# A change to a kernel

A Trainium2 kernel in raw Bass. Each change is traced through the code before it is run; then its result is given, and at the end why.

## The inputs

From the reference program:

~~~python
kernel_name = 'mk_seq_preln_d2_jaxref_r8_522aa0'
~~~

The reference program's inputs, by name, type and shape:

~~~text
L0_attn_encodings: float32 [32, 256, 128]
L0_attn_attn_W: float32 [128, 384]
L0_attn_attn_b: float32 [384]
L0_attn_out_W: float32 [128, 128]
L0_attn_out_b: float32 [128]
L0_ffn_gate: float32 [128, 8]
L0_ffn_W1: float32 [8, 128, 256]
L0_ffn_b1: float32 [8, 256]
L0_ffn_W2: float32 [8, 256, 128]
L0_ffn_b2: float32 [8, 128]
L1_attn_qkv_w: float32 [128, 384]
L1_attn_qkv_b: float32 [384]
L1_attn_out_w: float32 [128, 128]
L1_attn_out_b: float32 [128]
L1_ffn_gate_kernel: float32 [128, 8]
L1_ffn_w0_kernel: float32 [8, 128, 256]
L1_ffn_w1_kernel: float32 [8, 128, 256]
L1_ffn_wo_kernel: float32 [8, 256, 128]
~~~

## The kernel

This version passes the check below. Parts that the changes do not touch are left out, as marked.

~~~python
from contextlib import ExitStack
import concourse.bass as bass
from concourse import mybir
ALU = mybir.AluOpType
ACT = mybir.ActivationFunctionType
AX = mybir.AxisListType
F32 = mybir.dt.float32
F32R = mybir.dt.float32r
BF16 = mybir.dt.bfloat16
U32 = mybir.dt.uint32
I32 = mybir.dt.int32
P = 128
D = 128
SEQ = 256
TILES = SEQ // P
HEADS = 16
HD = D // HEADS
GROUPS = 4
SLOTS = HEADS // GROUPS
EXPERTS = 8
HID = 256
CHUNKS = HID // P
# ... lines 23 to 27 left out
RING = 3
VG, VC = 137, 32
VW = GROUPS * VG
ATTN_SLOTS = 12
UNITS = 3 * GROUPS
PICKS = 2
# ... lines 34 to 42 stand in the diff
SPILL = EXPERTS * STRIDE
TURN_AT = ({(3, 4): 0, (3, 8): 1, (4, 1): 2, (4, 4): 3, (4, 7): 4, (4, 10): 5, (5, 1): 6, (5, 4): 7, (5, 7): 8, (5, 10): 9,
            (6, 1): 10, (6, 4): 11, (6, 7): 12, (6, 10): 13, (7, 3): 14, (7, 7): 15, (7, 10): 16},
           {(3, 5): 0, (3, 9): 1, (4, 5): 2, (4, 9): 3, (5, 5): 4, (5, 8): 5, (5, 11): 6, (6, 1): 7, (6, 3): 8, (6, 5): 9,
            (6, 7): 10, (6, 9): 11, (6, 11): 12, (7, 2): 13, (7, 5): 14, (7, 8): 15, (7, 11): 16})
LAST_STATIC = 17
class Batch:
    def __init__(self, least, loop, count, unroll=RING):
        self.exists = least >= 0 and least < count
        self.past = least >= count
        self.least = min(least, count - 1) if loop is None else least
        self.number = self.least if loop is None else loop * unroll + least
        self.ring = self.least % RING
        self.turn = self.least // RING if loop is None else loop * (unroll // RING) + least // RING
# ... lines 57 to 64 stand in the diff
        for slot in range(slots):
            work(lambda back, i=i: Batch(i - back, None, count, unroll), slot)
    with eng.Fori(0, (count - first) // unroll) as loop:
        for u in range(unroll):
            for slot in range(slots):
                work(lambda back, u=u: Batch(first + u - back, loop, count, unroll), slot)
    for i in range(count, count + deepest):
        for slot in range(slots):
            work(lambda back, i=i: Batch(i - back, None, count, unroll), slot)
            if also:
                also(i, slot)
def run(eng, count, blocks, last):
    for layer, (attention, prepare, table, feed_forward) in enumerate(blocks):
        turns = TURN_AT[layer]
        def with_attention(i, slot):
            step = i - count - layer
# ... lines 81 to 86 left out
            table(step, slot)
            if (step, slot) in turns:
                feed_forward(lambda back: Batch(turns[(step, slot)] - back, None, GRANULES, UNROLL), 0)
        def shifted(at, slot):
            attention(at, slot)
# ... lines 92 to 98 stand in the diff
    with ExitStack() as ctx:
        def sb(name, shape, dt=F32):
            return ctx.enter_context(nc.sbuf_tensor(name, shape, dt))
        def sem(name):
            return ctx.enter_context(nc.semaphore(name))
        X = sb("X", [P, BATCHES * TILES, D])
# ... lines 105 to 109 left out
        xn = sb("xn", [P, TILES, D])
# ... lines 111 to 147 left out
        x_row = sb("x_row", [P, RING, PICKS, TILES, ROW])
# ... lines 149 to 154 left out
        hot = sb("hot", [P, PICKS, TILES, EXPERTS], BF16)
        taken = sb("taken", [P, RING, 3, EXPERTS], BF16)
        place = sb("place", [P, PICKS, TILES, EXPERTS])
        expert_rows = sb("expert_rows", [P, TILES, EXPERTS], BF16)
        row_at = sb("row_at", [P, RING, PICKS, TILES], U32)
        odds = sb("odds", [P, TILES, 2])
        both_odds = sb("both_odds", [P, TILES])
# ... lines 162 to 175 stand in the diff
        z_flat = kz[:, :, :, :].rearrange("p a b c -> p (a b c)")
        p_flat = probs[:, :, :, :].rearrange("p a b c -> p (a b c)")
        d_flat = w_down[:, :, :, :].rearrange("p e c d -> p (e c d)")
        b_up_flat = b_up[:, :, :].rearrange("p e c -> p (e c)")
        def region(at, *shape):
# ... lines 181 to 183 left out
            names = "abc"[:len(shape)]
            return p_flat[:, at:at + n].rearrange("p (" + " ".join(names) + ") -> p " + " ".join(names), **{k: a for k, a in zip(names, shape)})
        xs = region(0, UNROLL, TILES, ROW)
        h_rows = region(3120, 2, TILES * HID)
        h_t = region(4144, 2, CHUNKS * SEQ)
        y_row = region(5168, RING, TILES, D)
# ... lines 190 to 205 stand in the diff
        def up_flat(k, part):
            return ((q_flat, s_flat), (k_flat, z_flat))[k][part]
        def up_w(k, part, e):
            return up_flat(k, part)[:, e * HID:(e + 1) * HID]
        def up_raw(k, e):
            return (raw_b if k else raw_up)[:, e, :]
        ps = ctx.enter_context(nc.psum_tensor("ps", [P, 8, 512], F32))
        BS, BT, BO, BA, BR = (0, 1, 6), (2, 3), 4, 5, 7
# ... lines 214 to 218 left out
        S = {n: sem("a_" + n) for n in names + ["r_ok"]}
        rnames = """shift_ok xn_ok t_ps rt_ok lg_ps lg_ok top_ok pick_ok pick_f_ok hot_ok taken_ok next_ok
            odds_ok sum_ok id_ok g_ok tail_ok pos_ps place_ok row_ok""".split()
        R = {n: sem("r_" + n) for n in rnames}
        fnames = "t_ps xh_ok xl_ok up_ps silu_ok h_ok ht_ps ht_ok y_ps raw_ok y_ok".split()
        F = {n: sem("f_" + n) for n in fnames}
        rows_sent = [sem(f"rows_sent{r}") for r in range(RING)]
        written = [sem(f"written{r}") for r in range(RING)]
# ... lines 227 to 233 stand in the diff
        x_first, x_rest = sem("x_first"), sem("x_rest")
        w_attn = [sem("w_attn0"), sem("w_attn1")]
        w_raw_in = [sem("w_raw_in0"), sem("w_raw_in1")]
        w_gate_in, w_ffn_in, w_split = sem("w_gate_in"), sem("w_ffn_in"), sem("w_split")
        up_in, up2_in, up_hi, up_split = sem("up_in"), sem("up2_in"), sem("up_hi"), sem("up_split")
        masks_ok, consts_dve, kz_ok = sem("masks_ok"), sem("consts_dve"), sem("kz_ok")
        kz_zero, causal_ok, no_floor = sem("kz_zero"), sem("causal_ok"), sem("no_floor")
        b_v_wide, b_v_ps, b_out_ok = sem("b_v_wide"), sem("b_v_ps"), sem("b_out_ok")
        dve_chain, pool_chain = sem("dve_chain"), sem("pool_chain")
        pool_passed, dve_passed, sp_passed = sem("pool_passed"), sem("dve_passed"), sem("sp_passed")
        stored = sem("stored")
        block = ctx.enter_context(nc.Block())
        def after(eng, s, b, per, count, base):
            if b.exists:
                eng.wait_ge(s, b.number * per + (base * per + count))
            elif b.past:
                eng.wait_ge(s, b.number * per + (base * per + per))
        STACK_DMAS = 3 * SLOTS + 3
        def stacks_done(eng, b, layer):
            if b.exists:
                eng.wait_ge(stacks_in[b.ring], (b.turn + (layer * TURNS[b.ring] + 1)) * (16 * STACK_DMAS))
        def after_norms(eng, s, first, second, layer):
            done = layer * (BATCHES + LAG) + 1
            if first.exists:
                eng.wait_ge(s, first.number + done)
            elif second.exists:
                eng.wait_ge(s, second.number + LAG + done)
            else:
                eng.wait_ge(s, first.number + done)
        def tiles(b):
            return X[:, bass.ds(b.number * TILES, TILES), :]
        def one_tile(b, t):
            return X[:, b.number * TILES + t, :]
        def v_view(r, kt, n):
            return v_pad[:, r, kt, :].rearrange("p (g x) -> p g x", g=GROUPS)[:, :, 0:SLOTS * VC]\
# ... lines 269 to 275 stand in the diff
        def xs_turn(b, layer):
            return b.sixth + layer * ((GRANULES - b.six + UNROLL - 1) // UNROLL)
        def granule_turn(b, layer):
            return b.turn + layer * (GRANULES // RING)
# ... lines 280 to 282 left out
        def _(sp):
            sp.dma_start(X[:, 0:FIRST * TILES, :], x_view[:, 0:FIRST * TILES, :]).then_inc(x_first, 16)
# ... lines 285 to 290 left out
            sp.dma_start(X[:, FIRST * TILES:, :], x_view[:, FIRST * TILES:, :]).then_inc(x_rest, 16)
# ... lines 292 to 295 left out
                sp.dma_start(dst[:, :, :], up.rearrange("e d h -> d e h")).then_inc(signal, 16)
            def load_down(layer):
                sp.dma_start(w_down[:, :, :, :], w["down"][layer].rearrange("e (c p) d -> p e c d", p=P)).then_inc(w_ffn_in, 16)
# ... lines 299 to 307 stand in the diff
            for layer in range(2):
                base = layer * BATCHES
                def step(at, slot):
                    b = at(0)
                    if layer and b.exists:
                        if b.least == 0:
                            for r in range(RING):
                                sp.wait_ge(written[r], 32 * (GRANULES // RING))
                        after(sp, combined, at(1), 1, 1, 0)
                        sp.sem_inc(sp_passed)
                        if b.least == 0:
                            sp.wait_ge(table_ok, 1)
                        for s in range(PICKS):
                            sp.dma_start(y_back[:, s, :, :], back_view[s][:, bass.ds(b.number * TILES, TILES), :]).then_inc(y_in, 16)
                    b = at(layer)
                    at_ring = at(RING + layer)
                    if b.exists:
# ... lines 325 to 328 left out
                        for part in (0, 1, 2):
# ... lines 330 to 334 left out
                            for c in range(SLOTS):
                                row = 32 * part + HD * c
                                dst = kz[row:row + HD, b.ring, :, :].rearrange("p (g c) t -> p g c t", c=SLOTS)[:, :, c, :]
                                sp.dma_start(dst.bitcast(F32), halves[32 * c:32 * c + 32, b.ring, 1 + 2 * (part == 2), :].bitcast(F32))\
                                  .then_inc(stacks_in[b.ring], 16)
                pipeline(sp, BATCHES, 4 + layer, 1, step)
                sp.wait_ge(S["pv_ok"], BATCHES * GROUPS * (layer + 1))
                if layer:
                    sp.dma_start(raw_b, w["up"][1][1].rearrange("e d h -> d e h")).then_inc(up2_in, 16)
# ... lines 344 to 350 stand in the diff
                        back = at(UNROLL)
                        if layer == 0 and b.least == 4:
                            sp.wait_ge(up_split, EXPERTS)
                            sp.dma_start(b_down, w["b2"].rearrange("e d -> (e d)").partition_broadcast(P)).then_inc(b_in, 16)
# ... lines 355 to 360 stand in the diff
                            sp.sem_inc(sp_passed)
                            after(sp, F["t_ps"], back, 1, 1, layer * GRANULES)
# ... lines 363 to 369 stand in the diff
                    sp.wait_ge(F["y_ps"], GRANULES)
                    load_down(1)
            for r in range(RING):
                sp.wait_ge(written[r], 2 * 32 * (GRANULES // RING))
            sp.wait_ge(F["y_ps"], 2 * GRANULES)
            sp.wait_ge(F["y_ok"], 2 * GRANULES)
# ... lines 376 to 380 left out
            for b in range(0, BATCHES, 4):
                sp.wait_ge(last_ok, b // 4 + 1)
                sp.dma_start(out_view[:, b * TILES:(b + 4) * TILES, :], X[:, b * TILES:(b + 4) * TILES, :]).then_inc(stored, 16)
            sp.wait_ge(stored, 16 * (BATCHES // 4))
        @block.gpsimd
        def _(pool):
            done = [0]
            def link(ins):
                done[0] += 1
                ins.then_inc(pool_chain, 1)
                pool.wait_ge(pool_chain, done[0])
            nc.gpsimd.memset(minus_half[:, :, :], -0.5)
            link(nc.gpsimd.memset(ident[:, :], 0.0))
            nc.gpsimd.affine_select(out=ident[:, :], in_=ident[:, :], compare_op=ALU.not_equal, fill=1.0,
                                    base=0, pattern=[[-1, P]], channel_multiplier=1).then_inc(masks_ok, 1)
# ... lines 396 to 398 left out
            nc.gpsimd.affine_select(out=one_rows[:, :], in_=one_rows[:, :], compare_op=ALU.is_ge, fill=0.0,
                                    base=97, pattern=[[2, HEADS]], channel_multiplier=-1).then_inc(masks_ok, 1)
            link(nc.gpsimd.memset(mask, 0.0))
            nc.gpsimd.affine_select(out=mask, in_=mask, compare_op=ALU.is_ge, fill=NEG,
                                    base=0, pattern=[[-1, P]], channel_multiplier=1).then_inc(masks_ok, 1)
            link(nc.gpsimd.memset(later[:, :, :], 1.0))
            nc.gpsimd.memset(ones_b[:, :], 1.0)
            nc.gpsimd.affine_select(out=before_b[:, :], in_=later[:, 1, :], compare_op=ALU.is_gt, fill=0.0,
                                    base=0, pattern=[[1, P]], channel_multiplier=-1).then_inc(lanes_ok, 1)
# ... lines 408 to 418 stand in the diff
            link(nc.gpsimd.memset(neg_max[:, :, 1, 2, :], FLOOR))
# ... lines 420 to 426 stand in the diff
            ins.then_inc(kz_zero, 1)
            pool.wait_ge(masks_ok, 3)
            nc.gpsimd.tensor_copy(mask_b[:, :], mask)
            nc.gpsimd.tensor_copy(ident_b[:, :], ident[:, :]).then_inc(causal_ok, 1)
            def parts(layer):
# ... lines 432 to 457 left out
                def send_row(b, k):
# ... lines 459 to 464 left out
                    nc.gpsimd.indirect_dma_start(out=rows_dram, out_offset=bass.IndirectOffsetOnAxis(ap=row_at[:, b.ring, s, t:t + 1], axis=0),
                                                 in_=x_row[:, b.ring, s, t, :], in_offset=None).then_inc(rows_sent[b.ring], 16)
                def select_unit(b, g, kind):
# ... lines 468 to 470 left out
                    nc.gpsimd.affine_select(out=view, in_=view, compare_op=ALU.is_ge, fill=0.0, base=0,
                                            pattern=[[0, SLOTS], [1, P]], channel_multiplier=-1).then_inc(S["p_sel"], 1)
                def attention(at, slot, ahead=None):
                    b0, b2, b3, b4, b5, b6, b7 = at(0), at(2), at(3), at(4), at(5), at(6), at(7)
# ... lines 475 to 483 left out
                    if slot == 7 and ahead and ahead.exists:
                        for s in range(PICKS):
# ... lines 486 to 490 left out
                            nc.gpsimd.tensor_tensor(tiles(ahead), tiles(ahead), y_back[:, s, :, :], ALU.add).then_inc((y_first, combined)[s], 1)
                    if slot == 2 and b4.exists and layer == 0:
                        after(pool, S["rd_ok"], b4, 1, 1, base)
                        nc.gpsimd.tensor_tensor(o_norm[:, :, :].rearrange("p t (h r) -> p (t h) r", r=HD), o_sum[:, :, :, :].rearrange("p a g r -> p (a g) r")[:, :, 0:HD],
                                                o_rden[:, :].unsqueeze(2).broadcast_to([P, TILES * HEADS, HD]), ALU.mult).then_inc(S["o_norm_ok"], 1)
                    if slot == 2 and b0.exists:
# ... lines 497 to 500 left out
                        nc.gpsimd.tensor_tensor(tiles(b0), tiles(b0), b_out[:, layer, :].unsqueeze(1).broadcast_to([P, TILES, D]),
                                                ALU.add).then_inc(S["b_ok"], 1)
                def feed_forward(at, slot):
                    b = at(5)
                    if b.exists:
                        after(pool, F["y_ok"], b, 1, 1, layer * GRANULES)
                        pool.sem_inc(pool_passed)
                        for t in range(TILES):
# ... lines 509 to 515 stand in the diff
            act.wait_ge(consts_dve, 1)
            act.wait_ge(masks_ok, 2)
            for r in range(RING - 1):
                ins = nc.scalar.activation(kz[96:P, r, :, :], one_rows[96:P, :].unsqueeze(2).broadcast_to([32, HEADS, SEQ]), ACT.Copy)
            ins.then_inc(kz_ok, 1)
            def norm_t_hi(b, base):
                after(act, S["t_ps"], b, 1, 1, base)
                nc.scalar.activation(xt_hi[:, b.ring, :], ps[:, BA, 0:SEQ], ACT.Copy).then_inc(S["xt_hi_ok"], 1)
            def parts(layer):
                base = layer * BATCHES
                def attention(at, slot, ahead=None):
                    b0, b1, b2, b3, b4, b5, b6 = (at(i) for i in range(7))
# ... lines 528 to 559 left out
                    if slot == 4 and b5.exists:
                        after(act, R["shift_ok"], b5, 1, 1, base)
                        past = at(5 + RING)
                        if past.exists:
# ... lines 564 to 569 stand in the diff
                    if slot == 5 and b0.exists:
                        if b0.least == 0:
                            act.wait_ge(w_attn[layer], 64)
# ... lines 573 to 597 left out
                def feed_forward(at, slot):
                    b1, b2, b3, b4, b5 = (at(i) for i in range(1, 6))
# ... lines 600 to 603 left out
                    if b5.exists:
                        after(act, *((F["y_ps"] if layer else F["raw_ok"]), b5, 1, 1, 0 if layer == 0 else fbase))
                        past = at(8)
                        if past.exists:
                            act.wait_ge(written[past.ring], (granule_turn(past, layer) + 1) * 32)
                        elif layer and b5.least < RING:
                            act.wait_ge(written[b5.ring], 32 * (GRANULES // RING))
# ... lines 611 to 617 left out
                    if layer == 0 and b3.exists:
                        if b3.least == 0:
                            act.wait_ge(w_gate_in, 48)
                            act.wait_ge(table_ok, 2 * layer + 1)
                        if b3.least == LAST_STATIC - 3:
                            act.wait_ge(table_ok, 2 * layer + 2)
# ... lines 624 to 640 left out
        def _(pe):
# ... lines 642 to 646 left out
            def parts(layer):
# ... lines 648 to 655 left out
                def attention(at, slot, ahead=None):
                    b0, b1, b2, b3, b4, b5, b6, b7 = (at(i) for i in range(8))
# ... lines 658 to 784 left out
                    if slot == 10 and b6.exists:
                        if b6.least == 0 and layer == 0:
                            pe.wait_ge(lanes_ok, 4)
                        after(pe, R["next_ok"], b6, 1, 1, base)
                        after(pe, S["qk_lo_ok"], b0, 1, 1, base)
                        after(pe, S["m_rep"], b2, 1, 1, base)
                        out = ps[:, BA, PO]
# ... lines 792 to 799 stand in the diff
                        nc.tensor.matmul(out[:, EXPERTS:], ones_b[:, :], kept[:, 1, :], start=False, stop=True, skip_group_check=True).then_inc(R["pos_ps"], 1)
                after_all = BATCHES * (layer + 1)
                ups = 1 + layer
                fbase = layer * GRANULES
                def feed_forward(at, slot):
                    b0, b1, b2, b3, b4, b5 = (at(i) for i in range(6))
                    if b0.least == LAST_STATIC:
                        pe.wait_ge(table_ok, 2 * layer + 2)
                    if b2.exists:
                        if b2.least == 0:
                            pe.wait_ge(table_ok, 2 * layer + 1)
# ... lines 811 to 855 left out
        def _(dve):
            for r in range(RING):
                nc.vector.memset(v_pad[:, r, :, :], 0.0)
            nc.vector.memset(m_pad[:, :, :].bitcast(F32), 0.0)
            nc.vector.memset(fill_bias[:, :], FILL)
# ... lines 861 to 866 stand in the diff
                for g in range(GROUPS):
                    at = g * VG + HD
                    ins = nc.vector.memset(v_pad[:, r, :, at:at + 3 * VC + 1:VC], 1.0)
            ins.then_inc(consts_dve, 1)
            chain = [1]
            def link(ins):
                chain[0] += 1
                ins.then_inc(dve_chain, 1)
                dve.wait_ge(dve_chain, chain[0])
            for layer in range(2):
                dve.wait_ge(w_attn[layer], 64)
                nc.vector.tensor_copy(o_norm[:, layer, :], b_v[:, layer:layer + 1].broadcast_to([P, D])).then_inc(b_v_wide, 1)
                dve.wait_ge(w_raw_in[layer], 16)
                link(nc.vector.tensor_copy(w_hi[:, layer, :, :], w_raw[:, layer, :, :]))
                nc.vector.tensor_tensor(w_lo[:, layer, :, :], w_raw[:, layer, :, :], w_hi[:, layer, :, :].bitcast(F32), ALU.subtract).then_inc(w_split, 1)
            dve.wait_ge(b_v_ps, 2)
            for layer in range(2):
                nc.vector.tensor_tensor(b_out[:, layer, :], b_out[:, layer, :], ps[:, BR, layer * D:(layer + 1) * D], ALU.add).then_inc(b_out_ok, 1)
            dve.wait_ge(masks_ok, 2)
            nc.vector.tensor_copy(kz[96:P, RING - 1, :, :], one_rows[96:P, :].unsqueeze(2).broadcast_to([32, HEADS, SEQ])).then_inc(kz_ok, 1)
            def parts(layer):
                base = layer * BATCHES
                def stats_of(b, late):
# ... lines 890 to 907 left out
                    nc.vector.tensor_scalar(var_eps[:, :, :], mv[:, :, :, 1], EPS, None, ALU.add).then_inc(S["ln_mv"], 1)
                def norm_t_lo(b):
                    after(dve, S["xt_hi_ok"], b, 1, 1, base)
                    nc.vector.tensor_tensor(xt_lo[:, b.ring, :], ps[:, BA, 0:SEQ], xt_hi[:, b.ring, :].bitcast(F32), ALU.subtract).then_inc(S["xt_lo_ok"], 1)
                def choose(b, past):
                    if layer == 0 and b.least == 0:
                        dve.wait_ge(lanes_ok, 3)
# ... lines 915 to 927 left out
                    nc.vector.tensor_copy(pick_f[:, :, :], pick[:, :, 0:PICKS]).then_inc(R["pick_f_ok"], 1)
                    after(dve, R["pick_f_ok"], b, 1, 1, base)
                    nc.vector.tensor_tensor(hot[:, :, :, :], pick_f[:, :, :].rearrange("p t s -> p s t").unsqueeze(3).broadcast_to([P, PICKS, TILES, EXPERTS]),
                                            lane[:, :].unsqueeze(1).unsqueeze(1).broadcast_to([P, PICKS, TILES, EXPERTS]), ALU.is_equal).then_inc(R["hot_ok"], 1)
# ... lines 932 to 944 left out
                def attention(at, slot, ahead=None):
                    b0, b1, b2, b3, b4, b5, b6 = (at(i) for i in range(7))
# ... lines 947 to 972 left out
                    if slot == 6 and b2.exists:
# ... lines 974 to 986 left out
                        nc.vector.tensor_reduce(m_pad[:, :, 96:P:2], pieces, AX.X, ALU.min).then_inc(S["nm_ok"], 1)
                        after(dve, S["nm_ok"], b2, 1, 1, base)
                        with nc.allow_low_precision(reason="one sum of two terms, the low half of the maximum"):
                            nc.vector.tensor_reduce(m_pad[:, :, 97:P:2], m, AX.X, ALU.add).then_inc(S["m_ok"], 1)
# ... lines 991 to 997 left out
                    if slot == 2 and b4.exists:
                        after(dve, S["ot_ps"], b4, 1, 1, base)
                        sums = [(gg, ps[:, BR, part * SEQ:(part + 1) * SEQ].rearrange("p (a b) -> p a b", b=32)[:, :, 0:(HD + 1) * n].rearrange("p a (g r) -> p a g r", g=n))
# ... lines 1001 to 1019 left out
                    if slot == 7 and b4.exists:
                        after(dve, S["y_ps"], b4, 1, 1, base)
                        after(dve, S["b_ok"], b4, 1, 1, base)
                        nc.vector.tensor_tensor(tiles(b4), tiles(b4), ps[:, BR, SEQ:2 * SEQ].rearrange("p (t d) -> p t d", t=TILES), ALU.add).then_inc(S["x_ok"], 1)
# ... lines 1024 to 1026 left out
                    if slot == 1 and b6.exists:
                        if b6.least == 0:
                            if layer == 0:
                                pass
                            else:
                                dve.wait_ge(count_ps, 2)
                                nc.vector.memset(taken[:, 0, 0, :], 0.0).then_inc(taken_zero, 1)
                                dve.wait_ge(taken_zero, 1)
                        choose(b6, at(7))
                    if slot == 8 and b6.exists:
                        after(dve, R["odds_ok"], b6, 1, 1, base)
                        tail = x_row[:, b6.ring, :, :, D]
                        nc.vector.tensor_reduce(both_odds[:, :], odds[:, :, :], AX.X, ALU.add).then_inc(R["sum_ok"], 1)
# ... lines 1040 to 1042 left out
                        nc.vector.tensor_tensor(tail[:, 1, :], tail[:, 0, :], odds[:, :, 0], ALU.mult).then_inc(R["tail_ok"], 1)
                    if slot == 11 and b6.exists:
                        if b6.least in (EARLY, BATCHES - 1):
# ... lines 1046 to 1106 stand in the diff
                    if layer == 0 and b5.exists:
                        if b5.least == 0:
                            dve.wait_ge(b_in, 16)
                            dve.wait_ge(table_ok, 2 * layer + 1)
                        if b5.least == LAST_STATIC - 5:
                            dve.wait_ge(table_ok, 2 * layer + 2)
# ... lines 1113 to 1115 left out
                        nc.vector.tensor_tensor(y, y, b_down[:, bass.ds(off, D)].unsqueeze(1).broadcast_to([P, TILES, D]), ALU.add).then_inc(F["raw_ok"], 1)
                    if b1.exists:
                        after(dve, F["xh_ok"], b1, 1, 1, fbase)
                        after(dve, F["up_ps"], b4, 1, 1, fbase)
                        nc.vector.tensor_tensor(xt_lo[:, b1.ring, :], ps[:, BX, 0:SEQ], xt_hi[:, b1.ring, :].bitcast(F32), ALU.subtract).then_inc(F["xl_ok"], 1)
# ... lines 1121 to 1124 left out
                    if b2.exists:
                        after(dve, F["up_ps"], b2, 1, 1, fbase)
                        after(dve, F["ht_ps"], b4, 1, 1, fbase)
                        if layer:
                            after(dve, F["silu_ok"], b2, 1, 1, 0)
                            nc.vector.tensor_tensor(h_rows[:, b2.pair, :], h_rows[:, b2.pair, :], ps[:, BU[1][b2.pair], :], ALU.mult).then_inc(F["h_ok"], 1)
# ... lines 1131 to 1133 left out
            def last():
                for i in range(BATCHES // 4):
                    part = X[:, i * 4 * TILES:(i + 1) * 4 * TILES, :]
                    dve.wait_ge(last_in[i % RING], 32 * (i // RING + 1))
                    nc.vector.tensor_tensor(part, part, back4[i % RING][:, 0, :, :], ALU.add).then_inc(last_a, 1)
                    dve.wait_ge(last_a, i + 1)
                    nc.vector.tensor_tensor(part, part, back4[i % RING][:, 1, :, :], ALU.add).then_inc(last_ok, 1)
# ... lines 1141 to 1150 left out
        return nc.dram_tensor(name, a.shape, mybir.dt.from_np(a.dtype), kind="ExternalInput").ap()
# ... lines 1152 to 1175 left out
~~~

## The check

Each version is built for the chip and then run in the instruction-level simulator with its race detector on. The run must end, and the outputs must be finite and agree with the reference within bounds. A version can fail by a data race, a semaphore race, a deadlock, NaN or inf, wrong values, a read of memory that it has not written, or a refusal by the build. The simulator fills memory that was never written with NaN and refuses most reads of bytes that still belong to an earlier tile.

## Change 1, to the kernel above

~~~diff
--- before.py
+++ after.py
@@ -34,9 +34,9 @@
 GRANULE = 256
 TOKENS = 32 * SEQ
 EARLY = 26
-GRANULES_A = ((EARLY * 512 + 8 * 255) // GRANULE)
-GRANULES_B = (((32 - EARLY) * 512 + 8 * 255) // GRANULE)
-GRANULES = GRANULES_A + GRANULES_B
+GRANULES = 72
+GRANULES_A = -((8 * 255 - EARLY * 512) // GRANULE)
+GRANULES_B = GRANULES - GRANULES_A
 UNROLL = 12
 STRIDE = GRANULE + TOKENS
 ROW = D + 2
@@ -57,8 +57,8 @@
         self.pair = self.least % 2
         self.six = self.least % UNROLL
         self.sixth = self.least // UNROLL if loop is None else loop + least // UNROLL
-def pipeline(eng, count, deepest, slots, work, also=None, unroll=RING, done=0):
-    first = deepest
+def pipeline(eng, count, deepest, slots, work, also=None, unroll=RING, done=0, static=0):
+    first = max(deepest, static)
     while (count - first) % unroll:
         first += 1
     for i in range(done, first):
@@ -92,7 +92,7 @@
         def after_combine(at, slot):
             attention(lambda back: at(back + 1), slot, at(0))
         pipeline(eng, count, 8 + layer, ATTN_SLOTS, after_combine if layer else shifted, with_attention)
-        pipeline(eng, GRANULES, 8, 1, feed_forward, unroll=UNROLL, done=len(turns))
+        pipeline(eng, GRANULES, 8, 1, feed_forward, unroll=UNROLL, done=len(turns), static=LAST_STATIC + 1)
     last()
 def build(nc, w, x_dram, out_dram):
     BATCHES = x_dram.shape[0]
@@ -162,14 +162,18 @@
         before_b = sb("before_b", [P, P], BF16)
         ones_b = sb("ones_b", [P, P], BF16)
         steps32 = sb("steps32", [P, 32])
-        tri8 = sb("tri8", [P, EXPERTS, EXPERTS])
+        tri16 = sb("tri16", [P, 2 * EXPERTS, 2 * EXPERTS])
         j_lane = sb("j_lane", [P, GRANULES_A])
-        spare = sb("spare", [P, PICKS, ROW])
         y_back = sb("y_back", [P, PICKS, TILES, D])
         tables = sb("tables", [P, 4, GRANULES], I32)
-        ends = sb("ends", [P, 2, 2, EXPERTS])
+        ends = sb("ends", [P, 2, EXPERTS])
+        region_at = sb("region_at", [P, 2, EXPERTS])
+        done_e = sb("done_e", [P, 3, EXPERTS])
         start_e = sb("start_e", [P, EXPERTS + 1])
+        start16 = sb("start16", [P, 2 * EXPERTS + 1])
+        starts = sb("starts", [P, EXPERTS], I32)
         mask = y_back[:, 0, 0, :]
+        spare = x_row[:, RING - 1, 0, :, :]
         q_flat = q_stack[:, :, :, :].rearrange("p a b c -> p (a b c)")
         k_flat = halves[:, :, :, :].rearrange("p a b c -> p (a b c)")
         s_flat = up_part[:, :, :].rearrange("p e h -> p (e h)")
@@ -190,16 +194,13 @@
         b_down = raw_up[:, :, :].rearrange("p e h -> p (e h)")[:, 0:EXPERTS * D]
         raw_b = region(4096, EXPERTS, HID)
         back4 = [p_flat[:, a:a + 2048].rearrange("p (s t d) -> p s t d", s=PICKS, d=D) for a in (0, 2048, 4096)]
-        def table_space(part):
-            span = GRANULES_B if part else GRANULES_A
-            flat, small = y_back[:, :, :, :].rearrange("p s t d -> p (s t d)"), xn[:, :, :].rearrange("p t d -> p (t d)")
-            count_e, need_e, upto_e, delta_e = (small[:, a:a + EXPERTS] for a in (0, 8, 16, 24))
-            sums_e = small[:, 32:32 + EXPERTS * EXPERTS].rearrange("p (a b) -> p a b", a=EXPERTS)
-            e_j, b_j = (small[:, a:a + span] for a in (96, 96 + GRANULES_A))
-            many_e = flat[:, 0:EXPERTS * 32].rearrange("p (a b) -> p a b", a=EXPERTS)
-            past_j = flat[:, 0:span * EXPERTS].rearrange("p (a b) -> p a b", a=span)
-            places = (count_e, many_e, need_e, sums_e, upto_e, delta_e, past_j, past_j, e_j, b_j)
-            return places
+        t_flat = y_back[:, :, :, :].rearrange("p s t d -> p (s t d)")
+        t_small = xn[:, :, :].rearrange("p t d -> p (t d)")
+        def space(flat, at, *shape):
+            n = 1
+            for a in shape:
+                n *= a
+            return flat[:, at:at + n] if len(shape) == 1 else flat[:, at:at + n].rearrange("p (a b) -> p a b", a=shape[0])
         rows_dram = nc.dram_tensor("rows_dram", [SPILL + GRANULE, ROW], F32, kind="Internal").ap()
         back_dram = nc.dram_tensor("back_dram", [PICKS * TOKENS, D], F32, kind="Internal").ap()
         back_view = [back_dram[s * TOKENS:(s + 1) * TOKENS, :].rearrange("(p n) d -> p n d", p=P) for s in range(PICKS)]
@@ -227,7 +228,7 @@
         xs_in = [sem(f"xs_in{r}") for r in range(UNROLL)]
         y_in, combined, filled, b_in = sem("y_in"), sem("combined"), sem("filled"), sem("b_in")
         count_ps, table_ok, tab, spare_ok, lanes_ok = sem("count_ps"), sem("table_ok"), sem("tab"), sem("spare_ok"), sem("lanes_ok")
-        taken_zero = sem("taken_zero")
+        taken_zero, starts_ok, spare_zero = sem("taken_zero"), sem("starts_ok"), sem("spare_zero")
         last_in = [sem(f"last_in{r}") for r in range(RING)]
         last_a, last_ok, y_first = sem("last_a"), sem("last_ok"), sem("y_first")
         stacks_in = [sem(f"stacks_in{r}") for r in range(RING)]
@@ -269,7 +270,7 @@
                 .rearrange("p g (c y) -> p g c y", c=SLOTS)[:, :, :, 0:n]
         TURNS = [(BATCHES - r + RING - 1) // RING for r in range(RING)]
         FIRST = 4
-        TAB = 17
+        TAB = (20, 20)
         LAG = 5
         def turns_before(b, layer):
             return b.turn + layer * TURNS[b.ring]
@@ -299,9 +300,6 @@
             sp.wait_ge(w_split, 2)
             load_up(raw_up, w["up"][0][0], up_in)
             load_down(0)
-            sp.wait_ge(spare_ok, 1)
-            for k in range(EXPERTS + 1):
-                sp.dma_start(rows_dram[k * STRIDE:k * STRIDE + GRANULE, :].rearrange("(p t) c -> p t c", t=TILES), spare[:, :, :]).then_inc(filled, 16)
             def sp_queries(b, part):
                 sp.dma_start(q_stack[32 * part:32 * part + 32, b.ring, :, :].bitcast(F32), halves[:, b.ring, 2 * (part == 1), :].bitcast(F32))\
                   .then_inc(stacks_in[b.ring], 16)
@@ -344,7 +342,6 @@
                 sp.wait_ge(table_ok, 2 * layer + 1)
                 for r in range(RING):
                     sp.wait_ge(rows_sent[r], 64 * (TURNS[r] * layer + (EARLY - r + RING - 1) // RING))
-                sp.wait_ge(filled, 16 * (1 + EXPERTS))
                 def granule(at, slot):
                     b = at(0)
                     if b.exists:
@@ -355,6 +352,14 @@
                         if b.least == LAST_STATIC:
                             for r in range(RING):
                                 sp.wait_ge(rows_sent[r], 64 * TURNS[r] * (layer + 1))
+                            sp.wait_ge(spare_ok, layer + 1)
+                            if layer == 0:
+                                sp.dma_start(rows_dram[SPILL:SPILL + GRANULE, :].rearrange("(p t) c -> p t c", t=TILES), spare[:, :, :]).then_inc(filled, 16)
+                            sp.wait_ge(starts_ok, layer + 1)
+                            for k in range(EXPERTS):
+                                at_row = sp.value_load(starts[0:1, k:k + 1], min_val=0, max_val=SPILL)
+                                sp.dma_start(rows_dram[bass.ds(at_row, GRANULE), :].rearrange("(p t) c -> p t c", t=TILES), spare[:, :, :]).then_inc(filled, 16)
+                            sp.wait_ge(filled, 16 * (1 + EXPERTS * (layer + 1)))
                             sp.wait_ge(table_ok, 2 * layer + 2)
                         if back.exists:
                             sp.wait_ge(written[back.ring], (granule_turn(back, layer) + 1) * 32)
@@ -363,7 +368,7 @@
                             sp.sem_inc(sp_passed)
                         base_row = sp.value_load(tables[0:1, 0, bass.ds(b.number, 1)], min_val=0, max_val=SPILL)
                         sp.dma_start(xs[:, b.six, :, :], rows_dram[bass.ds(base_row, GRANULE), :].rearrange("(p t) c -> p t c", t=TILES)).then_inc(xs_in[b.six], 16)
-                pipeline(sp, GRANULES, UNROLL, 1, granule, unroll=UNROLL)
+                pipeline(sp, GRANULES, UNROLL, 1, granule, unroll=UNROLL, static=LAST_STATIC + 1)
                 if layer == 0:
                     sp.wait_ge(F["raw_ok"], GRANULES)
                     load_up(raw_up, w["up"][1][0], up_in)
@@ -408,11 +413,10 @@
             nc.gpsimd.iota(lane[:, :], pattern=[[1, EXPERTS]], base=0, channel_multiplier=0, allow_small_or_imprecise_dtypes=True).then_inc(lanes_ok, 1)
             nc.gpsimd.iota(steps32[:, :], pattern=[[GRANULE, 32]], base=0, channel_multiplier=0, allow_small_or_imprecise_dtypes=True)
             nc.gpsimd.iota(j_lane[:, :], pattern=[[1, GRANULES_A]], base=0, channel_multiplier=0, allow_small_or_imprecise_dtypes=True)
-            link(nc.gpsimd.memset(tri8[:, :, :], 1.0))
-            nc.gpsimd.affine_select(out=tri8[:, :, :], in_=tri8[:, :, :], compare_op=ALU.is_ge, fill=0.0, base=0,
-                                    pattern=[[1, EXPERTS], [-1, EXPERTS]], channel_multiplier=0).then_inc(lanes_ok, 1)
-            link(nc.gpsimd.memset(spare[:, :, :], 0.0))
-            nc.gpsimd.memset(spare[:, :, D + 1:D + 2], 1.0).then_inc(spare_ok, 1)
+            nc.gpsimd.iota(region_at[:, :, :], pattern=[[0, 2], [STRIDE, EXPERTS]], base=0, channel_multiplier=0, allow_small_or_imprecise_dtypes=True)
+            link(nc.gpsimd.memset(tri16[:, :, :], 1.0))
+            nc.gpsimd.affine_select(out=tri16[:, :, :], in_=tri16[:, :, :], compare_op=ALU.is_ge, fill=0.0, base=0,
+                                    pattern=[[1, 2 * EXPERTS], [-1, 2 * EXPERTS]], channel_multiplier=0).then_inc(lanes_ok, 1)
             nc.gpsimd.affine_select(out=later[:, 0, :], in_=later[:, 0, :], compare_op=ALU.is_gt, fill=0.0,
                                     base=0, pattern=[[-1, P]], channel_multiplier=1).then_inc(masks_ok, 1)
             nc.gpsimd.memset(neg_max[:, :, 0, 1:3, :], FLOOR)
@@ -420,7 +424,7 @@
             nc.gpsimd.affine_select(out=neg_max[:, :, 1, 2, :], in_=neg_max[:, :, 1, 2, :], compare_op=ALU.not_equal, fill=3e38,
                                     base=-(P - 1), pattern=[[0, RING], [0, HEADS]], channel_multiplier=1).then_inc(masks_ok, 1)
             for e in range(EXPERTS):
-                ins = nc.gpsimd.memset(expert_rows[:, :, e:e + 1], float(STRIDE // P * e + GRANULE // P))
+                ins = nc.gpsimd.memset(expert_rows[:, :, e:e + 1], float(STRIDE // P * e))
             ins.then_inc(lanes_ok, 1)
             for r in range(RING):
                 ins = nc.gpsimd.memset(kz[0:96, r, :, :].bitcast(F32), 0.0)
@@ -509,7 +513,13 @@
                             nc.gpsimd.indirect_dma_start(out=back_dram, out_offset=bass.IndirectOffsetOnAxis(ap=xs[:, b.six, t, D + 1:D + 2].bitcast(U32), axis=0),
                                                          in_=y_row[:, b.ring, t, :], in_offset=None,
                                                          bounds_check=PICKS * TOKENS - 1, oob_is_err=False).then_inc(written[b.ring], 16)
-                return attention, lambda k, e: None, lambda step, slot: None, feed_forward
+                def table(step, slot):
+                    if step == 7 and slot == 10:
+                        pool.wait_ge(rows_sent[RING - 1], 64 * TURNS[RING - 1] * (layer + 1))
+                        nc.gpsimd.memset(spare[:, :, :], 0.0).then_inc(spare_zero, 1)
+                        pool.wait_ge(spare_zero, layer + 1)
+                        nc.gpsimd.memset(spare[:, :, D + 1:D + 2], 1.0).then_inc(spare_ok, 1)
+                return attention, lambda k, e: None, table, feed_forward
             run(pool, BATCHES, [parts(0), parts(1)], lambda: None)
         @block.scalar
         def _(act):
@@ -564,6 +574,8 @@
                             act.wait_ge(rows_sent[past.ring], (turns_before(past, layer) + 1) * 64)
                         elif layer and b5.least < RING:
                             act.wait_ge(rows_sent[b5.ring], TURNS[b5.ring] * 64)
+                        if layer and b5.least == RING - 1:
+                            act.wait_ge(filled, 16 * (1 + EXPERTS))
                         for t in range(TILES):
                             ins = nc.scalar.activation(x_row[:, b5.ring, :, t, 0:D], one_tile(b5, t).unsqueeze(1).broadcast_to([P, PICKS, D]), ACT.Identity, bias=row_shift[:, t:t + 1], scale=rstd[:, 1, t:t + 1])
                         ins.then_inc(R["xn_ok"], 1)
@@ -792,8 +804,7 @@
                         kept = taken[:, b6.ring, :, :]
                         if b6.least in (EARLY, BATCHES - 1):
                             counted = taken[:, (b6.ring if b6.least == EARLY else (b6.ring + 1) % RING), 0:1, :]
-                            nc.tensor.matmul(ps[:, BA, 0:2 * EXPERTS].rearrange("p (a e) -> p a e", a=2), ones_b[:, :], counted.broadcast_to([P, 2, EXPERTS]), start=True, stop=False, skip_group_check=True)
-                            nc.tensor.matmul(ps[:, BA, EXPERTS:2 * EXPERTS], ones_b[:, :], expert_rows[:, 0, :], start=False, stop=True, skip_group_check=True).then_inc(count_ps, 1)
+                            nc.tensor.matmul(ps[:, BA, 0:EXPERTS], ones_b[:, :], counted[:, 0, :], start=True, stop=True, skip_group_check=True).then_inc(count_ps, 1)
                         nc.tensor.matmul(out, before_b[:, :], kept[:, 1:3, :].rearrange("p a e -> p (a e)"), start=True, stop=False, skip_group_check=True)
                         nc.tensor.matmul(out, ones_b[:, :], expert_rows[:, :, :].rearrange("p t e -> p (t e)"), start=False, stop=False, skip_group_check=True)
                         nc.tensor.matmul(out, ones_b[:, :], kept[:, 0:1, :].broadcast_to([P, TILES, EXPERTS]), start=False, stop=False, skip_group_check=True)
@@ -861,6 +872,7 @@
             nc.vector.memset(mv[:, :, :, :], 1.0)
             nc.vector.memset(odds[:, :, :], 1.0)
             nc.vector.memset(start_e[:, EXPERTS:EXPERTS + 1], 2.0 * SPILL)
+            nc.vector.memset(start16[:, 2 * EXPERTS:], 2.0 * SPILL)
             nc.vector.memset(taken[:, :, :, :], 0.0).then_inc(dve_chain, 1)
             dve.wait_ge(dve_chain, 1)
             for r in range(RING):
@@ -1046,61 +1058,114 @@
                             part = int(b6.least != EARLY)
                             dve.wait_ge(count_ps, 2 * layer + part + 1)
                             after(dve, R["pos_ps"], b6, 1, 1, base)
-                            nc.vector.tensor_copy(ends[:, part, :, :].rearrange("p a e -> p (a e)"), ps[:, BA, 0:2 * EXPERTS]).then_inc(tab, 1)
+                            nc.vector.tensor_copy(ends[:, part, :], ps[:, BA, 0:EXPERTS]).then_inc(tab, 1)
                         rows_of(b6)
                 def prepare(k, e):
                     dve.wait_ge(up_hi, EXPERTS * (layer + k) + e + 1)
                     nc.vector.tensor_tensor(up_w(k, 1, e), up_raw(k, e), up_w(k, 0, e).bitcast(F32), ALU.subtract).then_inc(up_split, 1)
                 def table(step, slot):
                     if step == 1 and slot >= 6:
-                        table_part(0, slot - 5)
+                        table_early(slot - 5)
                     if step == 2 and slot <= 10:
-                        table_part(0, slot + 7)
-                    if step == 6 and slot <= 8:
-                        table_part(1, 2 * slot + 1)
-                        if slot < 8:
-                            table_part(1, 2 * slot + 2)
-                def table_part(part, k):
-                    count_e, many_e, need_e, sums_e, upto_e, delta_e, past_j, gone_j, e_j, b_j = table_space(part)
-                    first, span = (0, GRANULES_A) if part == 0 else (GRANULES_A, GRANULES_B)
-                    to = tables[:, :, first:first + span]
-                    dve.wait_ge(tab, TAB * (2 * layer + part) + k)
-                    if k == 1 and part == 0:
-                        ins = nc.vector.tensor_copy(count_e, ends[:, 0, 0, :])
-                    if k == 1 and part == 1:
-                        ins = nc.vector.tensor_tensor(count_e, ends[:, 1, 0, :], ends[:, 0, 0, :], ALU.subtract)
+                        for k in range(min(2 * slot, slot + 3), min(2 * slot + 2, slot + 4)):
+                            table_early(k + 7)
+                    if step == 6:
+                        for k in range(min(2 * slot, slot + 6), min(2 * slot + 2, slot + 7)) if slot < 14 else ():
+                            table_rest(k + 1)
+                def table_early(k):
+                    need1, need, upto, behind, delta, cut = (space(t_small, EXPERTS * i, EXPERTS) for i in range(6))
+                    e_j, b_j = space(t_small, 64, GRANULES_A), space(t_small, 160, GRANULES_A)
+                    many, sums, past = space(t_flat, 0, EXPERTS, 32), space(t_flat, 256, EXPERTS, EXPERTS), space(t_flat, 0, GRANULES_A, EXPERTS)
+                    to = tables[:, :, 0:GRANULES_A]
+                    wide = [P, GRANULES_A, EXPERTS]
+                    dve.wait_ge(tab, sum(TAB) * layer + k)
+                    if k == 1:
+                        ins = nc.vector.tensor_tensor(many, ends[:, 0, :].unsqueeze(2).broadcast_to([P, EXPERTS, 32]), steps32[:, :].unsqueeze(1).broadcast_to([P, EXPERTS, 32]), ALU.is_ge)
                     if k == 2:
-                        ins = nc.vector.tensor_tensor(many_e, count_e.unsqueeze(2).broadcast_to([P, EXPERTS, 32]), steps32[:, :].unsqueeze(1).broadcast_to([P, EXPERTS, 32]), ALU.is_gt)
+                        ins = nc.vector.tensor_reduce(need1, many, AX.X, ALU.add)
                     if k == 3:
-                        ins = nc.vector.tensor_reduce(need_e, many_e, AX.X, ALU.add)
+                        ins = nc.vector.tensor_scalar(need, need1, -1.0, None, ALU.add)
                     if k == 4:
-                        ins = nc.vector.tensor_tensor(sums_e, tri8[:, :, :], need_e.unsqueeze(1).broadcast_to([P, EXPERTS, EXPERTS]), ALU.mult)
+                        ins = nc.vector.tensor_tensor(sums, tri16[:, 0:EXPERTS, 0:EXPERTS], need.unsqueeze(1).broadcast_to([P, EXPERTS, EXPERTS]), ALU.mult)
                     if k == 5:
-                        ins = nc.vector.tensor_reduce(upto_e, sums_e, AX.X, ALU.add)
+                        ins = nc.vector.tensor_reduce(upto, sums, AX.X, ALU.add)
                     if k == 6:
-                        ins = nc.vector.scalar_tensor_tensor(out=start_e[:, 0:EXPERTS], in0=upto_e, scalar=-float(GRANULE), in1=ends[:, part, 1, :], op0=ALU.mult, op1=ALU.add)
+                        ins = nc.vector.tensor_tensor(behind, need, upto, ALU.subtract)
                     if k == 7:
-                        ins = nc.vector.tensor_tensor(delta_e, start_e[:, 1:EXPERTS + 1], start_e[:, 0:EXPERTS], ALU.subtract)
+                        ins = nc.vector.scalar_tensor_tensor(out=start_e[:, 0:EXPERTS], in0=behind, scalar=float(GRANULE), in1=region_at[:, 0, :], op0=ALU.mult, op1=ALU.add)
                     if k == 8:
-                        ins = nc.vector.tensor_tensor(past_j, upto_e.unsqueeze(1).broadcast_to([P, span, EXPERTS]), j_lane[:, 0:span].unsqueeze(2).broadcast_to([P, span, EXPERTS]), ALU.is_le)
+                        ins = nc.vector.tensor_tensor(delta, start_e[:, 1:EXPERTS + 1], start_e[:, 0:EXPERTS], ALU.subtract)
                     if k == 9:
-                        ins = nc.vector.tensor_reduce(e_j, past_j, AX.X, ALU.add)
+                        ins = nc.vector.tensor_tensor(past, upto.unsqueeze(1).broadcast_to(wide), j_lane[:, :].unsqueeze(2).broadcast_to(wide), ALU.is_le)
                     if k == 10:
-                        ins = nc.vector.tensor_tensor(gone_j, past_j, delta_e.unsqueeze(1).broadcast_to([P, span, EXPERTS]), ALU.mult)
+                        ins = nc.vector.tensor_reduce(e_j, past, AX.X, ALU.add)
                     if k == 11:
-                        ins = nc.vector.tensor_reduce(b_j, gone_j, AX.X, ALU.add)
+                        ins = nc.vector.tensor_tensor(past, past, delta.unsqueeze(1).broadcast_to(wide), ALU.mult)
                     if k == 12:
-                        ins = nc.vector.scalar_tensor_tensor(out=b_j, in0=j_lane[:, 0:span], scalar=float(GRANULE), in1=b_j, op0=ALU.mult, op1=ALU.add)
+                        ins = nc.vector.tensor_reduce(b_j, past, AX.X, ALU.add)
                     if k == 13:
+                        ins = nc.vector.scalar_tensor_tensor(out=b_j, in0=j_lane[:, :], scalar=float(GRANULE), in1=b_j, op0=ALU.mult, op1=ALU.add)
+                    if k == 14:
                         ins = nc.vector.tensor_scalar(to[:, 0, :], b_j, start_e[:, 0:1], float(SPILL), ALU.add, ALU.min)
+                    if k == 15:
+                        ins = nc.vector.tensor_scalar(cut, upto, float(GRANULES_A), None, ALU.min)
+                    if k == 16:
+                        ins = nc.vector.scalar_tensor_tensor(out=done_e[:, 0, :], in0=behind, scalar=-float(GRANULES_A), in1=cut, op0=ALU.max, op1=ALU.add)
+                    if k == 17:
+                        ins = nc.vector.tensor_scalar(e_j, e_j, float(EXPERTS - 1), None, ALU.min)
+                    if k >= 18:
+                        ins = nc.vector.tensor_scalar(to[:, k - 17, :], e_j, float((HID, D, CHUNKS)[k - 18]), None, ALU.mult)
+                    ins.then_inc(tab if k < 20 else table_ok, 1)
+                def table_rest(k):
+                    V = 2 * EXPERTS
+                    need, upto, behind, delta = (space(t_small, V * i, V) for i in range(4))
+                    e_j, b_j, w_j = (space(t_small, 96 + 32 * i, GRANULES_B) for i in range(3))
+                    many, sums, past = space(t_flat, 0, V, 32), space(t_flat, 0, V, V), space(t_flat, 0, GRANULES_B, V)
+                    to = tables[:, :, GRANULES_A:]
+                    wide = [P, GRANULES_B, V]
+                    lanes = j_lane[:, 0:GRANULES_B]
+                    before_e, upto_e = (done_e[:, a:a + 2, :].rearrange("p a e -> p (a e)") for a in (0, 1))
+                    region = region_at[:, :, :].rearrange("p a e -> p (a e)")
+                    dve.wait_ge(tab, sum(TAB) * layer + TAB[0] + k)
+                    if k == 1:
+                        ins = nc.vector.tensor_tensor(many, ends[:, :, :].rearrange("p a e -> p (a e)").unsqueeze(2).broadcast_to([P, V, 32]), steps32[:, :].unsqueeze(1).broadcast_to([P, V, 32]), ALU.is_gt)
+                    if k == 2:
+                        ins = nc.vector.tensor_reduce(upto_e, many, AX.X, ALU.add)
+                    if k == 3:
+                        ins = nc.vector.tensor_tensor(need, upto_e, before_e, ALU.subtract)
+                    if k == 4:
+                        ins = nc.vector.tensor_tensor(sums, tri16[:, :, :], need.unsqueeze(1).broadcast_to([P, V, V]), ALU.mult)
+                    if k == 5:
+                        ins = nc.vector.tensor_reduce(upto, sums, AX.X, ALU.add)
+                    if k == 6:
+                        ins = nc.vector.tensor_tensor(behind, upto_e, upto, ALU.subtract)
+                    if k == 7:
+                        ins = nc.vector.scalar_tensor_tensor(out=start16[:, 0:V], in0=behind, scalar=float(GRANULE), in1=region, op0=ALU.mult, op1=ALU.add)
+                    if k == 8:
+                        ins = nc.vector.tensor_tensor(delta, start16[:, 1:V + 1], start16[:, 0:V], ALU.subtract)
+                    if k == 9:
+                        ins = nc.vector.tensor_tensor(past, upto.unsqueeze(1).broadcast_to(wide), lanes.unsqueeze(2).broadcast_to(wide), ALU.is_le)
+                    if k == 10:
+                        ins = nc.vector.tensor_reduce(e_j, past, AX.X, ALU.add)
+                    if k == 11:
+                        ins = nc.vector.tensor_tensor(past, past, delta.unsqueeze(1).broadcast_to(wide), ALU.mult)
+                    if k == 12:
+                        ins = nc.vector.tensor_reduce(b_j, past, AX.X, ALU.add)
+                    if k == 13:
+                        ins = nc.vector.scalar_tensor_tensor(out=b_j, in0=lanes, scalar=float(GRANULE), in1=b_j, op0=ALU.mult, op1=ALU.add)
                     if k == 14:
+                        ins = nc.vector.tensor_scalar(to[:, 0, :], b_j, start16[:, 0:1], float(SPILL), ALU.add, ALU.min)
+                    if k == 15:
+                        ins = nc.vector.tensor_scalar(w_j, e_j, float(EXPERTS), float(EXPERTS), ALU.is_ge, ALU.mult)
+                    if k == 16:
+                        ins = nc.vector.tensor_tensor(e_j, e_j, w_j, ALU.subtract)
+                    if k == 17:
                         ins = nc.vector.tensor_scalar(e_j, e_j, float(EXPERTS - 1), None, ALU.min)
-                    if k >= 15:
-                        ins = nc.vector.tensor_scalar(to[:, k - 14, :], e_j, float((HID, D, CHUNKS)[k - 15]), None, ALU.mult)
-                    if k < 17:
-                        ins.then_inc(tab, 1)
-                    else:
-                        ins.then_inc(table_ok, 1)
+                    if k == 18:
+                        nc.vector.tensor_tensor(starts[:, :], ends[:, 1, :], region_at[:, 0, :], ALU.add).then_inc(starts_ok, 1)
+                    if k >= 18:
+                        ins = nc.vector.tensor_scalar(to[:, k - 17, :], e_j, float((HID, D, CHUNKS)[k - 18]), None, ALU.mult)
+                    ins.then_inc(tab if k < 20 else table_ok, 1)
                 fbase = layer * GRANULES
                 def feed_forward(at, slot):
                     b1, b2, b3, b4, b5 = (at(i) for i in range(1, 6))
~~~

### Trace

1. The diff, in order.
- Constants: `GRANULES` 78 → 72, `GRANULES_A` 59 → 45, `GRANULES_B` 19 → 27.
- `pipeline` gains `static`; the engines' and SP's granule pipelines pass 18.
- Buffers: `tri8` → `tri16`, `spare` becomes a view of `x_row` ring 2, `ends` is halved, and `region_at`, `done_e`, `start16`, `starts` are new. `table_space` → `space`.
- Semaphores: `starts_ok` and `spare_zero` are new; `TAB` becomes (20, 20).
- SP: the early fills go. At granule 17 there are a spill fill, eight dynamic fills, and waits on `filled` and `table_ok`.
- Pool: `region_at` iota, `tri16`, `expert_rows` without its offset, `spare` memsets at step 7 slot 10.
- Scalar: a `filled` wait in layer 1.
- PE: one count matmul into bank `BA` columns 0:8.
- DVE: `table_early` (20 parts) and `table_rest` (20 parts), with a new slot schedule.

2. Constants. (2040 − 13312)//256 = −11272//256 = −45, so A = 45. Counts at `EARLY` sum to 26·512 = 13312, and full granules number at least 11272/256 = 44.03, hence 45. All first-table granules are therefore full. In total Σceil(c/256) ≤ 18424//256 = 71, so the rest needs at most 26 of 27. The sizing holds.

3. Does `pipeline` still reach granule 17 statically? SP: first = max(12, 18) = 18, and 54 % 12 = 6 advances it to 24. Engines: first = 24, done = 17, so 17..23 are static and 48 remain in 4 loops of 12. In the loop, least of `b5` runs 19..30, so `b5.least == 12` cannot repeat there. 72 divides by 3 and by 12, so `granule_turn` adds 24 and `xs_turn` adds 6. These are consistent.

4. Early table schedule. At step 1, slots 6..11 give k = 1..6. At step 2 the range is `min(2 * slot, slot + 3)` to `min(2 * slot + 2, slot + 4)`, plus 7:
- slot 0: 7, 8; slot 1: 9, 10; slot 2: 11, 12;
- slot 3: 13; slot 4: 14; and so on to slot 10: 20.
All 20 parts are issued. The `ends` copy adds 1 to `tab`, so part 1's wait for 1 is met; parts 1..19 bring it to 20; part 20 raises `table_ok` to 1.

5. Early arithmetic. `is_ge` against 0, 256, … counts floor(c/256)+1, and part 3 subtracts 1. Part 16 computes max(need−upto, −45) + min(upto, 45). With upto ≤ 45 this is need; with upto > 45 it is max(45−previous, 0). This is the number taken from each expert, as required. Storage: `past` 45·8 = 360 of 512, `b_j` ends at 205 of 256.

6. Rest table schedule. `table_rest` needs k = 1..20, since only k = 20 does `ins.then_inc(tab if k < 20 else table_ok, 1)` on `table_ok`. The caller is `if step == 6:` with `range(min(2 * slot, slot + 6), min(2 * slot + 2, slot + 7)) if slot < 14`, and passes k + 1:
- slot 0: 1, 2; slot 1: 3, 4; slot 2: 5, 6; slot 3: 7, 8; slot 4: 9, 10;
- slot 5: min(10, 11) = 10 to min(12, 12) = 12, so 11, 12;
- slot 6: 12 to 13, so 13; slot 7: 14; slot 8: 15; slot 9: 16; slot 10: 17;
- slot 11: min(22, 17) = 17 to min(24, 18) = 18, so 18;
- slots 12 and 13 would give 19 and 20.

7. Do slots 12 and 13 exist? The call is `pipeline(eng, count, 8 + layer, ATTN_SLOTS, ..., with_attention)`, whose tail runs `for slot in range(slots)` and `also(i, slot)`, with `ATTN_SLOTS = 12`. Slots are 0..11; `TURN_AT` also stops at 11. `table(step, slot)` is called with that slot, and no branch for step 7 exists in the DVE's `table`. Lines 81 to 86, between the computing of `step` and that call, are left out; nothing printed suggests that they remap the slot. The removed code ended at slot 8 with part 17, so it fitted. Parts 19 and 20 are never issued.

8. Who waits? After layer 0's attention `table_ok` is 1. The writers of `table_ok` printed are only part 20 of each function. SP, at granule 17, reaches `sp.wait_ge(table_ok, 2 * layer + 2)`, which is 2. PE has the same wait for `b0.least == LAST_STATIC`. On the DVE itself, `if b5.least == LAST_STATIC - 5` waits for 2 when i = 17, with nothing behind it that could raise it except layer 1's parts on the same in-order queue. Those come later in its program. The value 2 is thus unreachable: every schedule stops there, in layer 0.

9. Could something else be met first? Fills at granule 17: Pool waits `rows_sent[RING - 1]` for 64·TURNS[2], clears `spare`, waits `spare_zero`, sets the ones and raises `spare_ok`. SP waits `spare_ok`. Row sends from ring 2 have therefore read `x_row` before it is overwritten. No overlap is left open.

10. `starts`: part 18 is issued (slot 11), so `starts_ok` reaches 1 and the `value_load` reads written bytes. Start = e·8448 + count, at most 8192 above the region's base, and 256 rows fit. Granules 0..16 read only full granules below count, so the fills do not touch them. `filled` reaches 16·9 = 144, exactly the wait.

11. Count matmul: `counted[:, 0, :]` is [128, 8] and writes 8 columns with start and stop. The DVE copies `ps[:, BA, 0:EXPERTS]` after `count_ps` and `pos_ps`, so PE's count matmul and the position matmuls behind it in that bank are complete by then.

12. Rest table storage: `many` 16·32 = 512 of 512, `past` 27·16 = 432, `w_j` ends at 187 of 256. `tab` before part 1 is 20 + 1 = 21, which meets `TAB[0] + 1`. Space: `tri16` adds 768 bytes and `spare` frees 1040, so growth is slight. `start16`'s last column is set by a memset ahead of `dve_chain`.

13. Weighing. No earlier race or unwritten read appears in the printed lines. The missing parts 19 and 20 are certain on every schedule, and leave `table_ok` at 1 under waits for 2 on SP, PE and DVE. The forecast is a deadlock in layer 0 at about granule 12 to 17.

Verdict before the run: it deadlocks (chance of passing: 4 in 100).

### Result

The version deadlocked.

~~~text
DeadlockException: Deadlock detected!
simulate(): machine quiescent with 5 timeline(s) still parked — deadlock:
  Core 0: DVE waits for an instruction of its own.
  The program has branches, so an instruction said to be still to come may never run.
  Core 0: DVE is stuck at I-19591 (TensorLoad, kernel.py:1178): table_ok (Sem191) is 1 and must be >= 2. DVE I-21652 (TensorScalarPtr, kernel.py:1117) would add 1, but comes 1037 instructions after this wait, on the same engine.
  Core 0: SP is stuck at I-631 (EventSemaphore, just before kernel.py:369): table_ok (Sem191) is 1 and must be >= 2. DVE I-21652 (TensorScalarPtr, kernel.py:1117) would add 1, but comes 1037 instructions after I-19591, where DVE is stuck.
  Core 0: PL is stuck at I-3131 (EventSemaphore, just before kernel.py:513): f_y_ok (Sem167) is 12 and must be >= 13. ACT I-6044 (Activation, kernel.py:624) would add 1, but comes 2 instructions after I-6042, where ACT is stuck; 59 more instructions would add to it.
  Core 0: ACT is stuck at I-6042 (EventSemaphore, just before kernel.py:624): f_raw_ok (Sem166) is 12 and must be >= 13. DVE I-19600 (TensorTensor, kernel.py:1181) would add 1, but comes 4 instructions after I-19591, where DVE is stuck; 23 more instructions would add to it.
  Core 0: PE is stuck at I-11382 (TensorLoad, kernel.py:825): table_ok (Sem191) is 1 and must be >= 2. DVE I-21652 (TensorScalarPtr, kernel.py:1117) would add 1, but comes 1037 instructions after I-19591, where DVE is stuck.
~~~

## Trying a fix

Trace steps 6 to 8 found this. The SP, PE and DVE lines show `table_ok` at 1 under waits for 2; line 1117 is part 20's write. With `ATTN_SLOTS` at 12, `slot + 6` stops at part 18. A repair can issue all 20 parts in the twelve slots of step 6.

~~~diff
--- before.py
+++ after.py
@@ -1071,5 +1071,5 @@
                             table_early(k + 7)
                     if step == 6:
-                        for k in range(min(2 * slot, slot + 6), min(2 * slot + 2, slot + 7)) if slot < 14 else ():
+                        for k in range(min(2 * slot, slot + 8), min(2 * slot + 2, slot + 9)):
                             table_rest(k + 1)
                 def table_early(k):
~~~

Slots 0 to 7 now issue two parts each and slots 8 to 11 one each: 16 + 4 = 20, in order. Part 20 raises `table_ok` to 2 in layer 0 and 4 in layer 1, and `tab` gains its 40 per layer. No buffer or semaphore changes. The risk is a fault that the deadlock hid: the dynamic fills, reuse of `x_row` ring 2 in layer 1, or the second table's values. Their printed arithmetic and waits hold, so a pass is likely. Chance of passing: 86 in 100.

The patched version passed the check.

The run confirms that the one changed range cures the fault: all twenty parts run and no hidden fault appeared. It was not run on a chip. No wait was added or removed, and the early table, fills and sizing stay. One reading in the try needs precision: line 1117 is "part 20's write", but in `table_early` of layer 1. The part missing from layer 0 belongs to `table_rest`.

## Why change 1 failed

The deciding rule, from the code, is that a wait on a semaphore raised only by the waiting engine needs enough increments ahead of it in that engine's order. Before the change, the second table had 17 parts and its schedule issued the last at slot 8, inside the slots that the pipeline offers. A chip would hang too: the Trainium skill's page on debugging hangs lists unsatisfiable semaphore waits as a cause. Not run.

The trace in hindsight. One remark in step 12 is false and does not bear on the verdict: `tri16` adds 768 bytes while `spare` frees 1040, and the other printed buffer changes do not make up the difference, so the buffers shrink rather than grow. Steps 6 to 8 hold and decided the case.

Step 7 rested on left-out lines between `step = i - count - layer` and the call of `table`. The deadlock, and the pass once the range was compressed into twelve slots, agree with its reading that slots 12 and 13 are not supplied.

The dynamic fills, the `spare` view and the two-table sizing stand unchanged in the patched version, which passed; this is simulator evidence only and says nothing about the chip.

To carry over. When a staged sequence is lengthened or its per-slot schedule rewritten, expand the ranges for every slot that the enclosing loop really offers, and confirm that the part raising the final semaphore is issued at all, and that it comes ahead of any wait for its count on the engine that issues it.
